# A change to a kernel

A Trainium2 kernel in raw Bass. Each change is traced through the code before it is run; then its result is given, and at the end why.

## The inputs

The reference program's inputs, by name, type and shape:

~~~text
x: float32 [32, 56, 256]
ctx_2048: float32 [32, 1500, 256]
mask_BxS2_ik0: int32 [32, 1500]
g_xattn: float32 [1]
g_ffn: float32 [1]
L0_xattn_Wq: float32 [256, 256]
L0_xattn_bq: float32 [256]
L0_xattn_Wk: float32 [256, 256]
L0_xattn_bk: float32 [256]
L0_xattn_Wv: float32 [256, 256]
L0_xattn_bv: float32 [256]
L0_xattn_Wo: float32 [256, 256]
L0_xattn_bo: float32 [256]
L0_xattn_ln_gamma: float32 [256]
L0_xattn_ln_beta: float32 [256]
L0_xattn_residual_scale: float32 []
L0_ffn_w_router: float32 [256, 8]
L0_ffn_w_fc: float32 [8, 256, 256]
L0_ffn_w_proj: float32 [8, 256, 256]
~~~

## The kernel

This version passes the check below. Parts that the changes do not touch are left out, as marked.

~~~python
import concourse.bass as bass
from concourse import mybir
from contextlib import ExitStack
B, S, D, T = 32, 56, 256, 1500
NH, HD = 16, 16
P = 128
KD = D // P
TC = 125
GC = 4
TG = TC * GC
NG = T // TG
NC = NG * GC
TOK = B * S
NP = B // 2
NS = NP - 2
PW = 2 * S
PG = 2 * NG
PC = 2 * NC
ST = 4
HS = NH // ST
HW = HS * HD
NE = 8
FT = 256
CAP = 1792
SH = 2
SL = SH * P
NU = (NS * PW * 2 + NE * (SL - 1)) // SL
UT = NU + NE
YR = 4
RR = 12 // SH
YS = 3
VW = HD + 1
PB = 6
UN = PC // 2
NW = 2 * NE
NB = 4
FILL = 10
CST = (P, NE, HS, KD, KD, PW, NE, NE * NE, CAP // SL, NU)
EPS = 1e-5
EXP_HI = 5.184705528587072e21
EXP_LO = 1.9287498479639178e-22
BIG = 3.0e38
FAR = 1.0e30
SCALE = HD ** -0.5
RES_SCALE_MAX = 0.3
def gated_cross_attention_moe(nc, a, slot_rows, slot_out, sums_dram, inv_dram, out):
    fp32, fp32r, i32, bf16 = mybir.dt.float32, mybir.dt.float32r, mybir.dt.int32, mybir.dt.bfloat16
    ALU = mybir.AluOpType
    ACT = mybir.ActivationFunctionType
    AX = mybir.AxisListType
    with ExitStack() as ctx:
        def sem(name):
            return ctx.enter_context(nc.semaphore(name))
        def sb(name, shape, dt=fp32, scope=ctx):
            return scope.enter_context(nc.sbuf_tensor(name, shape, dt))
        def plain(ap):
            return ap.bitcast(fp32)
        def wait(eng, s, value):
            if not isinstance(value, int) or value > 0:
                eng.wait_ge(s, value)
        def router_pair(i, q):
            if q == 3 and 2 <= i < NP - 1:
                return i - 2
            return NS - 1 if q == 1 and i == NP - 1 else None
        def ranked(i):
            return (NS - 2, NS - 1) if i == NP - 1 else (i - 3,) if i >= 3 else ()
        def squared(u):
            return h_sq[:, u % 2, 0:SH * D].rearrange("p (h d) -> p h d", h=SH)
        def shown(t, u):
            v = t[:, u % 2, :]
            return v[:, 0:SH * D] if u < NU else v.rearrange("p (m n) -> p m n", m=KD)[:, :, 0:2 * PW]
        def y_cols(i):
            return slice(i % YR * PW, (i % YR + 1) * PW)
        yT_hi = sb("yT_hi", [P, KD, YR * PW], fp32r)
        yT_lo = sb("yT_lo", [P, KD, YR * PW], fp32r)
        we_hi = sb("we_hi", [P, NW, KD, D], fp32r)
        we_lo = sb("we_lo", [P, NW, KD, D], fp32r)
        w_raw = sb("w_raw", [P, KD, D])
        wo = sb("wo", [P, KD, D])
        wr = sb("wr", [P, KD, NE])
        wr_2 = sb("wr_2", [P, KD, 2, NE], fp32r)
        cst = sb("cst", [P, sum(CST)])
        ident, rev_e, hmask, bk, bq, below_c, seg_c, upto_c, size_c, step_c = (cst[:, sum(CST[:i]):sum(CST[:i + 1])] for i in range(len(CST)))
        rowv = sb("rowv", [P, 4 * D + 3])
        bv, bo, gam, bet = (rowv[:, i * D:(i + 1) * D] for i in range(4))
        gates = rowv[:, 4 * D:4 * D + 3]
        tg = sb("tg", [P, 2])
        rs = sb("rs", [P, 1])
        logit = sb("logit", [P, NP, NE])
        below = sb("below", [P, PW], bf16)
        ones = sb("ones", [P, PW], bf16)
        pick_b = sb("pick_b", [P, 2, NE], bf16)
        cum_b = sb("cum_b", [P, 3, NE], bf16)
        hit = sb("hit", [P, 2, NE])
        pick = sb("pick", [P, NP, 2, NE])
        top = sb("top", [P, 2, NP])
        firstof = sb("firstof", [P, 2])
        place = sb("place", [P, 2, NE])
        spread = sb("spread", [P, NP, 2, NE])
        slot_f = sb("slot_f", [P, NS, 2])
        slot_i = sb("slot_i", [P, NS, 2], i32)
        back_f = sb("back_f", [P, NS, 2])
        back_i = sb("back_i", [P, NS, 2], i32)
        count = sb("count", [P, NE])
        more_c = sb("more_c", [P, NE, CAP // SL])
        upto = sb("upto", [P, NE, NE])
        tiles = sb("tiles", [P, NE])
        ends = sb("ends", [P, NE])
        begin = sb("begin", [P, NE])
        past = sb("past", [P, NU, NE])
        past_t = sb("past_t", [P, NU, NE])
        which = sb("which", [P, 4, NU])
        tab = sb("tab", [P, 2, NU], i32)
        e21 = sb("e21", [P, NP])
        pr1 = sb("pr1", [P, NP])
        pr2 = sb("pr2", [P, NP])
        w_tok = sb("w_tok", [P, 2, NE])
        acc = sb("acc", [P, NP, D])
        y_row = sb("y_row", [P, 2, D])
        zero_row = sb("zero_row", [P, D])
        held = [sb(f"held_{i}", [P, 1]) for i in range(3)]
        xq = sb("xq", [P, D])
        xn = sb("xn", [P, D])
        xr = sb("xr", [P, D])
        dlt = sb("dlt", [P, D])
        ctxo = sb("ctxo", [P, ST, PW])
        rec = sb("rec", [P, ST, PW])
        sums = sb("sums", [ST * ST * PW // HD, HD])
        mhalf = sb("mhalf", [P, 1])
        st6 = [sb(f"st6_{i}", [P, 6]) for i in range(3)]
        mv = [sb(f"mv_{i}", [P, 2]) for i in range(3)]
        var_e = [sb(f"var_e_{i}", [P, 1]) for i in range(3)]
        rstd = [sb(f"rstd_{i}", [P, 1]) for i in range(3)]
        att = ExitStack()
        wk_hi = sb("wk_hi", [P, KD, D], fp32r, scope=att)
        wk_lo = sb("wk_lo", [P, KD, D], fp32r, scope=att)
        wv_hi = sb("wv_hi", [P, KD, D], fp32r, scope=att)
        wv_lo = sb("wv_lo", [P, KD, D], fp32r, scope=att)
        wq = sb("wq", [P, KD, D], scope=att)
        m_bias = sb("m_bias", [P, B * NC], scope=att)
        xnT = sb("xnT", [P, KD, PW], scope=att)
        qT = sb("qT", [P, KD, PW], scope=att)
        raw = sb("raw", [P, 2, KD, TG], scope=att)
        c_hi = sb("c_hi", [P, 2, KD, TG], fp32r, scope=att)
        c_lo = sb("c_lo", [P, 2, KD, TG], fp32r, scope=att)
        kh = sb("kh", [P, 2, KD, TG], fp32r, scope=att)
        kl = sb("kl", [P, 2, KD, TG], fp32r, scope=att)
        vst = sb("vst", [P, 2, GC, NH, VW], scope=att)
        q_rnd = sb("q_rnd", [P, KD, S], fp32r, scope=att)
        q_rem = sb("q_rem", [P, KD, S], scope=att)
        q_hi = sb("q_hi", [P, 2, KD, HS, S], fp32r, scope=att)
        q_lo = sb("q_lo", [P, 2, KD, HS, S], fp32r, scope=att)
        early = ExitStack()
        wk = sb("wk", [P, KD, D], scope=early)
        wv = sb("wv", [P, KD, D], scope=early)
        mask_i = sb("mask_i", [P, B * NC], i32, scope=early)
        early.close()
        prob = sb("prob", [P, PB, NH * S], scope=att)
        att.close()
        ffn = ExitStack()
        rows = sb("rows", [P, RR, SH, D], scope=ffn)
        ys_hi = sb("ys_hi", [P, YS, KD, SL], fp32r, scope=ffn)
        ys_lo = sb("ys_lo", [P, YS, KD, SL], fp32r, scope=ffn)
# ... lines 164 to 166 left out
        h_lo = sb("h_lo", [P, NB, KD, FT], fp32r, scope=ffn)
        y2 = sb("y2", [P, NB, SH, D], scope=ffn)
        expert_out = sb("expert_out", [P, NS, 2, D], scope=ffn)
        ffn.close()
        sc_ps = ctx.enter_context(nc.psum_tensor("sc_ps", [P, 4, 512], fp32))
        k_ps = ctx.enter_context(nc.psum_tensor("k_ps", [P, KD, 512], fp32))
        v_ps = ctx.enter_context(nc.psum_tensor("v_ps", [P, 512], fp32))
        o_ps = ctx.enter_context(nc.psum_tensor("o_ps", [P, 512], fp32))
# ... lines 175 to 275 left out
        def bcast(ap, n):
            return ap.partition_broadcast(n)
        @block.sync
        def _(sp):
# ... lines 280 to 286 left out
            def load_group(n, s):
                wait(sp, ctx_split, KD * (n - 1))
                sp.dma_start(raw[:, s, :, :], a["ctxT"][bass.ds(n, 1)].squeeze(0)).then_inc(raw_in[s], 16)
            def gather_sums(i):
                sp.wait_ge(o_evac, 2 * i + 2)
                sp.dma_start(sums_dram, ctxo[HD:P:32, :, :].rearrange("q c n -> q (c n)")).then_inc(sums_out, 16)
                sp.wait_ge(sums_out, 16 * (i + 1))
                sp.dma_start(sums[:, :], sums_dram.rearrange("q (j k) -> (q j) k", k=HD)).then_inc(sums_in, 16)
            def spread_inverses(i):
                sp.wait_ge(rec_done, i + 1)
                sp.dma_start(inv_dram.rearrange("q (j k) -> (q j) k", k=HD), sums[:, :]).then_inc(inv_out, 16)
                sp.wait_ge(inv_out, 16 * (i + 1))
                wait(sp, op_done, i)
                for q in range(ST):
                    sp.dma_start(rec[q * 32:(q + 1) * 32, :, :].rearrange("p c n -> p (c n)"),
                                 inv_dram[q:q + 1, :].squeeze(0).partition_broadcast(32)).then_inc(inv_in, 16)
            def pack(i):
                sp.wait_ge(norm_done, i + 1)
                for q in range(ST):
                    sp.dma_start(rec[q * 32 + HD:q * 32 + 2 * HD, 0:ST:2, :],
                                 rec[q * 32:q * 32 + HD, 1:ST:2, :]).then_inc(packed, 16)
            def clear_slots(i):
                if i == 0:
                    sp.wait_ge(ones_done, 4)
                wait(sp, zeroed, 16 * i)
                sp.dma_start(slot_rows.rearrange("(e r) d -> r e d", r=CAP)[i * PW:(i + 1) * PW, :, :],
                             zero_row[0:PW, :].unsqueeze(1).to_broadcast([PW, NE, D])).then_inc(zeroed, 16)
            def pair(i):
                for q in range(PG):
                    if q == 4 and i > 0:
                        gather_sums(i - 1)
                    if i > 0 or q >= 2:
                        load_group(i * PG + q, q % 2)
                    if q == 2:
                        clear_slots(i)
                    if q == 4 and i > 0:
                        spread_inverses(i - 1)
                if i > 0:
                    pack(i - 1)
            for i in range(NP):
                pair(i)
            def load_slots(u):
                if u == 0:
                    sp.wait_ge(tab_done, 2)
                    sp.wait_ge(zeroed, 16 * NP)
                    for r in range(2):
                        sp.wait_ge(sent[r], 16 * NS)
                    sp.wait_ge(pv_done, B * NC)
                wait(sp, turned, u - RR + 1)
                row = sp.value_load(tab[0:1, 1, u:u + 1], min_val=0, max_val=NE * CAP - SL)
                sp.dma_start(rows[:, u % RR, :, :], slot_rows[bass.ds(row, SL), :].rearrange("(p h) d -> p h d", h=SH))\
                    .then_inc(rows_in[u % RR], 16)
            def store_slots(u):
                sp.wait_ge(y2_evac, u + 1)
                sp.dma_start(slot_out[u * SL:(u + 1) * SL, :].rearrange("(p h) d -> p h d", h=SH), y2[:, u % NB, :, :])\
                    .then_inc(y2_out[u % NB], 16)
            for u in range(RR):
# ... lines 344 to 346 left out
            for u in range(NU):
                store_slots(u)
                if u + RR < NU:
                    load_slots(u + RR)
                if u == 4 // SH:
                    pack(NP - 1)
            for f in range(NP // 2):
                if f < NS // 2:
                    sp.wait_ge(sum_done, 4 * f + 4)
                else:
                    sp.wait_ge(acc_done, 2 * NE)
                sp.dma_start(out[:, 2 * f:2 * f + 2, :], acc[0:PW, 2 * f:2 * f + 2, :]).then_inc(out_done, 16)
            sp.wait_ge(out_done, 16 * (NP // 2))
        @block.gpsimd
        def _(pool):
            pool.memset(mhalf[:, :], -0.5).then_inc(ones_done, 1)
            pool.memset(vst[:, :, :, :, HD:VW], 1.0).then_inc(ones_done, 1)
            pool.memset(zero_row[:, :], 0.0).then_inc(ones_done, 1)
            pool.memset(ones[:, :], 1.0).then_inc(ones_done, 1)
            pool.wait_ge(ones_done, 4)
            def inv_std(ln, i):
                pool.wait_ge(var_done[ln], i + 1)
                pool.tensor_tensor(rstd[ln][0:PW, :], var_e[ln][0:PW, :], mhalf[0:PW, :], ALU.pow)\
                    .then_inc(rstd_done[ln], 1)
            def x_plus_beta(i):
                pool.wait_ge(xr_in, 16 * i + 16)
                pool.tensor_tensor(xr[0:PW, :], xr[0:PW, :], bet[0:PW, :], ALU.add).then_inc(xb_done, 1)
            def expert_lo(i):
                pool.wait_ge(wehi_done, i + 1)
                pool.tensor_tensor(we_lo[:, bass.ds(i, 1), :, :].squeeze(1), w_raw[:, :, :],
                                   plain(we_hi[:, bass.ds(i, 1), :, :].squeeze(1)), ALU.subtract).then_inc(welo_done, 1)
            def send(j):
                pool.wait_ge(slot_done, j + 1)
                pool.wait_ge(zeroed, 16 * (j + 1))
                for r in range(2):
                    wait(pool, sent[r], 16 * j)
                    pool.indirect_dma_start(slot_rows[:, :], bass.IndirectOffsetOnAxis(ap=slot_i[0:PW, j, r:r + 1], axis=0),
                                            y_row[0:PW, j % 2, :], None).then_inc(sent[r], 16)
            def pair(i, first=False, late=False):
                expert_lo(i)
                if first:
                    inv_std(0, i + 1)
                if not late:
                    inv_std(0, i + 2)
                if not first:
                    x_plus_beta(i - 1)
                    inv_std(1, i - 1)
                for j in ranked(i):
                    send(j)
                if not first:
                    inv_std(2, i - 1)
            inv_std(0, 0)
            pool.wait_ge(scale_done, 4)
            pair(0, first=True)
            for i in range(1, NP - 2):
                pair(i)
            pair(NP - 2, late=True)
            pair(NP - 1, late=True)
            def fetch(j):
                for r in range(2):
                    pool.indirect_dma_start(expert_out[0:PW, j, r, :], None, slot_out[:, :],
                                            bass.IndirectOffsetOnAxis(ap=back_i[0:PW, j, r:r + 1], axis=0))\
                        .then_inc(expert_in[j][r], 16)
            x_plus_beta(NP - 1)
            inv_std(1, NP - 1)
            inv_std(2, NP - 1)
            pool.wait_ge(back_done, 1)
            for u in range(NU - NB, NU):
                pool.wait_ge(y2_out[u % NB], 16 * (u // NB + 1))
            for j in range(NS):
                fetch(j)
        @block.tensor
        def _(pe):
            def mm3(ps, w_h, w_l, m_h, m_l, first, last):
                pe.matmul(ps, w_h, m_h, start=first, stop=False)
                pe.matmul(ps, w_h, m_l, start=False, stop=False)
                return pe.matmul(ps, w_l, m_h, start=False, stop=last)
            def k_proj(n, m, s, side=None):
                if m == 0:
                    pe.wait_ge(ctx_split, KD * (n + 1))
                if side:
                    wait(pe, *side)
                wait(pe, k_lo, KD * (n - 1) + m + 1)
                ws = slice(m * P, (m + 1) * P)
                for k in range(KD):
                    last = mm3(k_ps[:, m, 0:TG], wk_hi[:, k, ws], wk_lo[:, k, ws], c_hi[:, s, k, :], c_lo[:, s, k, :],
                               k == 0, k == KD - 1)
                last.then_inc(kproj_done, 1)
            def v_proj(n, half, s):
                v_bank = first_v[half] if isinstance(n, int) and n == 0 else v_ps
                if v_bank is v_ps:
                    wait(pe, v_evac, 2 * n + half)
                for j in range(2):
                    cs = slice((2 * half + j) * TC, (2 * half + j + 1) * TC)
                    for k in range(KD):
                        last = mm3(v_bank[0:TC, j * D:(j + 1) * D], c_hi[:, s, k, cs], c_lo[:, s, k, cs],
                                   wv_hi[:, k, :], wv_lo[:, k, :], k == 0, k == KD - 1)
                last.then_inc(vproj_done, 1)
            def kv_terms(s, k):
                return ((wk_hi, c_hi[:, s, k, :]), (wk_hi, c_lo[:, s, k, :]), (wk_lo, c_hi[:, s, k, :])), \
                       ((c_hi[:, s, k, :], wv_hi), (c_hi[:, s, k, :], wv_lo), (c_lo[:, s, k, :], wv_hi))
            def kv_part(n, half, s, part, freed=()):
                if part == 0:
# ... lines 450 to 454 left out
                    wait(pe, v_evac, 2 * n + half)
                else:
                    pe.wait_ge(kpart_done, 2 * (n - 1) + half + 1)
                    pe.wait_ge(vpart_done, 2 * (n - 1) + half + 1)
# ... lines 459 to 474 left out
                if part == 0:
                    k_last.then_inc(kpart_done, 1)
                    v_last.then_inc(vpart_done, 1)
                else:
                    k_last.then_inc(kproj_done, 1)
                    v_last.then_inc(vproj_done, 1)
# ... lines 481 to 496 left out
            def pv(i, c):
# ... lines 498 to 503 left out
                for h in range(NH):
                    col, q = divmod(h, ST)
                    at = (h // HS % 2 * KD + h // (2 * HS)) * HS + h % HS
                    last = pe.matmul(o_ps[q * 32:q * 32 + VW, col * S:(col + 1) * S], vst[0:TC, c // GC % 2, c % GC, h, :],
                                     prob[0:TC, c % PB, at * S:(at + 1) * S], start=(c % NC == 0 and col == 0),
                                     stop=(c % NC == NC - 1), skip_group_check=True)
                last.then_inc(pv_done, 1)
            def x_transpose(i, bank=side_ps[0]):
                pe.wait_ge(xn_done, i + 1)
                for k in range(KD):
                    last = pe.transpose(bank[:, k * PW:(k + 1) * PW], xn[0:PW, k * P:(k + 1) * P], ident[0:PW, 0:PW])
                last.then_inc(xt_done, 1)
            def q_proj(i, bank=side_ps[0]):
                pe.wait_ge(xT_done, i + 1)
                for m in range(KD):
                    for k in range(KD):
                        last = pe.matmul(bank[:, m * PW:(m + 1) * PW], wq[:, k, m * P:(m + 1) * P], xnT[:, k, :],
                                         start=(k == 0), stop=(k == KD - 1))
                last.then_inc(qp_done, 1)
            def out_proj(i):
                pe.wait_ge(packed, 16 * ST * (i + 1))
                for k in range(KD):
                    last = pe.matmul(side_ps[1][0:PW, 0:D], rec[:, 2 * k, :], wo[:, k, :], start=(k == 0), stop=(k == KD - 1))
                last.then_inc(op_done, 1)
            def y_transpose(i):
                pe.wait_ge(y_done, i + 1)
                for k in range(KD):
                    last = pe.transpose(side_ps[1][:, k * PW:(k + 1) * PW], y_row[0:PW, i % 2, k * P:(k + 1) * P],
                                        ident[0:PW, 0:PW])
                last.then_inc(yt_done, 1)
            def router(i, bank):
                ts = y_cols(i)
                pe.matmul(bank[0:PW, :], yT_hi[:, 0, ts], wr_2[:, 0, :, :], start=True, stop=False, skip_group_check=True)
                for k in range(KD):
                    pe.matmul(bank[0:PW, 0:NE], yT_lo[:, k, ts], wr_2[:, k, 0, :], start=False, stop=False, skip_group_check=True)
                pe.matmul(bank[0:PW, :], yT_hi[:, 1, ts], wr_2[:, 1, :, :], start=False, stop=True, skip_group_check=True)\
                    .then_inc(lg_done, 1)
            def rank(i):
# ... lines 542 to 544 left out
                for j in js:
                    at = rank_ps[0:PW, j - js[0], :]
                    if j > 0:
                        pe.matmul(at, ones[0:PW, :], cum_b[0:PW, (j - 1) % 3, :], start=True, stop=False, skip_group_check=True)
                    last = pe.matmul(at, below[0:PW, :], pick_b[0:PW, j % 2, :], start=(j == 0), stop=True,
                                     skip_group_check=True)
                if i == NP - 1:
# ... lines 552 to 554 left out
            def pair(i):
# ... lines 556 to 568 left out
                for q in range(PG):
# ... lines 570 to 574 left out
                    if not (first and q == 0):
                        for d in range(GC, 0, -1):
                            pv(*((i, c - d) if q > 0 else (i - 1, PC - d)))
                    beside_pv(i, q, first, late, final)
                    if more:
# ... lines 580 to 594 left out
            def whole_lines(i):
                for _ in range(FILL // 2 if ranked(i) else FILL):
                    pe.sem_inc(pe_filler, 1)
            def beside_pv(i, q, first, late, final):
# ... lines 599 to 603 left out
                    rank(i)
                j = router_pair(i, q)
                if j is not None:
                    pe.wait_ge(ylo_done, j + 2)
                    pe.wait_ge(wr_split, 18)
                    router(j, logit_ps[0])
                if q == 3 and not final:
                    q_proj(i + 1)
                if q == 3 and not first:
                    out_proj(i - 1)
                if q == 5 and not late:
                    x_transpose(i + 2)
                if q == 5 and not first:
                    y_transpose(i - 1)
            pe.wait_ge(cst_in, 16)
            x_transpose(0, first_side)
            pe.wait_ge(wq_in, 16)
            q_proj(0, first_side)
            pe.wait_ge(wlo_done, 1)
            k_proj(0, 0, 0)
            k_proj(0, 1, 0)
            pe.wait_ge(wlo_done, 2)
            for half in range(2):
                v_proj(0, half, 0)
            pair(0)
            pe.wait_ge(wo_in, 16)
            for i in range(1, NP):
                pair(i)
            def turn(u):
                pe.wait_ge(rows_in[u % RR], 16 * (u // RR + 1))
                if u == 0:
                    pe.wait_ge(v_evac, NP * UN)
                wait(pe, yslo_done, u)
                for h in range(SH):
                    for k in range(KD):
                        last = pe.transpose(turn_ps[:, k, h * P:(h + 1) * P], rows[:, u % RR, h, k * P:(k + 1) * P], ident[:, :])
                last.then_inc(turned, 1)
            def hidden_turn(u):
                pe.wait_ge(sq_done, u + 1)
                if u == 0:
                    pe.wait_ge(k_lo, KD * NP * PG)
                wait(pe, hlo_done, u)
                for h in range(SH):
                    for k in range(KD):
                        last = pe.transpose(hturn_ps[:, k, h * P:(h + 1) * P], squared(u)[:, h, k * P:(k + 1) * P], ident[:, :])
                last.then_inc(hturned, 1)
            def expert_of(u):
                return pe.value_load(tab[0:1, 0, u:u + 1], min_val=0, max_val=2 * NE - 2) if u < NU else 2 * (u - NU)
            def moved(w, e2, k):
                return w[:, bass.ds(e2, 1), k, :].squeeze(1)
            def fc(u, e2):
                wait(pe, relu_done, u - 1)
                if u < NU:
                    pe.wait_ge(yslo_done, u + 1)
                    for h in range(SH):
                        ts = slice(h * P, (h + 1) * P)
                        for k in range(KD):
                            last = mm3(sc_ps[:, u % 2, h * D:(h + 1) * D], ys_hi[:, u % YS, k, ts], ys_lo[:, u % YS, k, ts],
                                       moved(we_hi, e2, k), moved(we_lo, e2, k), k == 0, k == KD - 1)
                else:
                    pe.wait_ge(ylo_done, NP + 1)
                    cs = slice(NS % YR * PW, (NS % YR + 2) * PW)
                    for m in range(KD):
                        ws = slice(m * P, (m + 1) * P)
                        for k in range(KD):
                            last = mm3(sc_ps[:, u % 2, m * FT:m * FT + 2 * PW], we_hi[:, e2, k, ws], we_lo[:, e2, k, ws],
                                       yT_hi[:, k, cs], yT_lo[:, k, cs], k == 0, k == KD - 1)
                last.then_inc(fc_done, 1)
            def proj(u, e2):
                n = P if u < NU else PW
                pe.wait_ge(hlo_done, u + 1)
                wait(pe, y2_evac, u - 1)
                for t in range(SH if u < NU else 2):
                    ts = slice(t * n, (t + 1) * n)
                    for k in range(KD):
                        last = mm3(sc_ps[0:n, 2 + u % 2, t * D:(t + 1) * D], h_hi[:, u % NB, k, ts], h_lo[:, u % NB, k, ts],
                                   moved(we_hi, e2 + 1, k), moved(we_lo, e2 + 1, k), k == 0, k == KD - 1)
                last.then_inc(y2_done, 1)
            pe.wait_ge(welo_done, NW)
            pe.wait_ge(tab_done, 2)
            for d in range(GC, 0, -1):
                pv(NP - 1, PC - d)
            turn(0)
            turn(1)
            pe.wait_ge(exp_done, B * NC)
            of = {}
            for u in range(UT):
                of[u] = expert_of(u)
                if u + 2 < NU:
                    turn(u + 2)
                fc(u, of[u])
                if 1 <= u <= NU:
                    hidden_turn(u - 1)
                if u >= 2:
                    proj(u - 2, of[u - 2])
                if u == 14 // SH:
                    pe.wait_ge(ylo_done, NP)
                    out_proj(NP - 1)
                if u == 22 // SH:
                    y_transpose(NP - 1)
                if u == 28 // SH:
                    pe.wait_ge(ylo_done, NP + 1)
                    for j in range(2):
                        router(NS + j, logit_ps[1][:, j * 2 * NE:(j + 1) * 2 * NE])
            for u in (UT - 2, UT - 1):
                proj(u, of[u])
        @block.scalar
        def _(act):
            def k_hi_evac(n, m, s):
                act.wait_ge(kproj_done, KD * n + m + 1)
                if m == 0:
                    wait(act, scores_done, GC * (n - 1))
                act.activation(kh[:, s, m, :], k_ps[:, m, 0:TG], ACT.Identity, bias=bk[:, m:m + 1]).then_inc(k_hi, 1)
            def ctx_high(n, s, count):
                act.wait_ge(raw_in[s], 16 * count)
                wait(act, kproj_done, KD * (n - 1))
                wait(act, vproj_done, 2 * (n - 1))
                act.activation(c_hi[:, s, :, :], raw[:, s, :, :], ACT.Copy).then_inc(ctx_hi, 1)
            def exps(i, c):
                n = i * PC + c
                act.wait_ge(scores_done, n + 1)
                wait(act, pv_done, n - PB + 1)
                act.activation(prob[0:TC, c % PB, :].rearrange("p (c n) -> p c n", c=2),
                               sc_ps[0:TC, 2 * (c % 2):2 * (c % 2) + 2, 0:NH * S // 2], ACT.Exp,
                               scale=SCALE, bias=m_bias[0:TC, bass.ds(n, 1)]).then_inc(exp_done, 1)
            def x_transposed(i, bank=side_ps[0]):
                act.wait_ge(xt_done, i + 1)
                wait(act, yt_done, i - 2)
                wait(act, qp_done, i)
                act.activation(xnT[:, :, :], bank[:, 0:KD * PW].rearrange("p (k n) -> p k n", k=KD),
                               ACT.Copy).then_inc(xT_done, 1)
            def y_transposed(i):
                act.wait_ge(yt_done, i + 1)
                act.activation(yT_hi[:, :, y_cols(i)], side_ps[1][:, 0:KD * PW].rearrange("p (k n) -> p k n", k=KD),
                               ACT.Copy).then_inc(yhi_done, 1)
            def load_matrix(i):
                wait(act, welo_done, i)
                act.dma_start(w_raw[:, :, :], a["we"][bass.ds(i, 1)].squeeze(0)).then_inc(wraw_in, 16)
            def expert_hi(i):
                act.wait_ge(wraw_in, 16 * i + 16)
                act.activation(we_hi[:, bass.ds(i, 1), :, :].squeeze(1), w_raw[:, :, :], ACT.Copy).then_inc(wehi_done, 1)
            def load_xq(i):
                wait(act, xn_done, i)
                act.dma_start(xq[0:PW, :], a["x"][bass.ds(i * PW, PW), :]).then_inc(xq_in, 16)
            def load_xr(i):
                wait(act, x1_done, i)
                act.dma_start(xr[0:PW, :], a["x"][bass.ds(i * PW, PW), :]).then_inc(xr_in, 16)
            def second_of_two(part):
                cols = slice(0, NS) if part == 0 else slice(NS, NP)
                act.wait_ge(diff_done, part + 1)
                act.activation(e21[0:PW, cols], e21[0:PW, cols], ACT.Exp).then_inc(e21_done, 1)
            def pair(i, first=False, late=False, final=False):
                for u in range(UN):
                    q, half = divmod(u, 2)
                    if first and u == 0:
                        load_xq(i + 1)
                    if u == 2 and not late:
                        load_xq(i + 2)
                    if u == 10:
                        load_xr(i)
                        if not final:
                            load_matrix(i + 1)
                    if half == 0 and not (final and q >= PG - 2):
                        ctx_high(i * PG + q + 2, q % 2, i * NG + q // 2 + 2)
                    if first and u == 2:
                        x_transposed(1)
                    if u == 10 and not late:
                        x_transposed(i + 2)
                    if u == 10 and not first:
                        y_transposed(i - 1)
                    exps(i, 2 * u)
                    if half == 1:
                        exps(i, 2 * u + 1)
                    if not (final and q == PG - 1):
                        k_hi_evac(i * PG + q + 1, half, (q + 1) % 2)
                    if half == 0:
                        exps(i, 2 * u + 1)
                    if u == 1:
                        expert_hi(i)
                    if u == 11 and final:
                        second_of_two(0)
            act.dma_start(xq[0:PW, :], a["x"][0:PW, :]).then_inc(xq_in, 16)
            act.dma_start(wk[:, :, :], a["wk"]).then_inc(wk_in, 16)
            act.dma_start(wq[:, :, :], a["wq"]).then_inc(wq_in, 16)
            act.dma_start(rowv[:, :], bcast(a["rows"], P)).then_inc(row_in, 16)
            ctx_high(0, 0, 1)
            x_transposed(0, first_side)
            for src, dst, arrived in ((wk, wk_hi, wk_in), (wv, wv_hi, wv_in)):
                act.wait_ge(arrived, 16)
                act.activation(dst[:, :, :], src[:, :, :], ACT.Copy).then_inc(whi_done, 1)
            ctx_high(1, 1, 1)
            act.wait_ge(row_in, 16)
            act.activation(tg[:, :], gates[:, 0:2], ACT.Tanh).then_inc(tanh_done, 1)
            load_matrix(0)
            act.wait_ge(cst_in, 16)
            for m in range(KD):
                k_hi_evac(0, m, 0)
            act.wait_ge(m_ready, 1)
            pair(0, first=True)
            for i in range(1, NP - 2):
                pair(i)
            pair(NP - 2, late=True)
            pair(NP - 1, late=True, final=True)
            def turned_high(u):
                act.wait_ge(turned, u + 1)
                wait(act, fc_done, u - YS + 1)
                act.activation(ys_hi[:, u % YS, :, :], turn_ps, ACT.Copy).then_inc(yshi_done, 1)
            def relu(u):
                act.wait_ge(fc_done, u + 1)
                wait(act, sq_done, u - 1)
                act.activation(shown(h_relu, u), shown(sc_ps, u), ACT.Relu).then_inc(relu_done, 1)
            def hidden_high(u):
                wait(act, y2_done, u - NB + 1)
                if u < NU:
                    act.wait_ge(hturned, u + 1)
                    act.activation(h_hi[:, u % NB, :, 0:SL], hturn_ps, ACT.Copy).then_inc(hhi_done, 1)
                else:
                    act.wait_ge(sq_done, u + 1)
                    act.activation(h_hi[:, u % NB, :, 0:PW * 2], shown(h_sq, u), ACT.Copy).then_inc(hhi_done, 1)
            turned_high(0)
            turned_high(1)
            for u in range(UT):
                if u + 2 < NU:
                    turned_high(u + 2)
                relu(u)
                if 1 <= u <= NU:
                    hidden_high(u - 1)
                if u >= NU:
                    hidden_high(u)
                if u == 22 // SH:
                    y_transposed(NP - 1)
                if u == 34 // SH:
                    second_of_two(1)
        @block.vector
        def _(dve):
            seq = [0]
            def then(ins):
                seq[0] += 1
                ins.then_inc(dve_seq, 1)
                dve.wait_ge(dve_seq, seq[0])
            def statistics(ln, i, src):
                dve.bn_stats(st6[ln][0:PW, :], src[0:PW, :]).then_inc(ln_step[ln], 1)
                dve.wait_ge(ln_step[ln], 2 * i + 1)
                dve.memset(held[ln][:, :], 0.0)
                dve.bn_aggr(mv[ln][0:PW, :], st6[ln][0:PW, :]).then_inc(ln_step[ln], 1)
                dve.wait_ge(ln_step[ln], 2 * i + 2)
                dve.tensor_scalar(var_e[ln][0:PW, :], mv[ln][0:PW, 1:2], EPS, None, ALU.add).then_inc(var_done[ln], 1)
            def normalised(ln, i, dst, src):
                dve.wait_ge(rstd_done[ln], i + 1)
                if ln == 0:
                    wait(dve, xt_done, i)
                return dve.tensor_scalar(dst[0:PW, :], src[0:PW, :], mv[ln][0:PW, 0:1], rstd[ln][0:PW, :],
                                         ALU.subtract, ALU.mult)
            def k_lo_evac(n, m, s):
                dve.wait_ge(k_hi, KD * n + m + 1)
                dve.scalar_tensor_tensor(kl[:, s, m, :], k_ps[:, m, 0:TG], bk[:, m:m + 1], plain(kh[:, s, m, :]),
                                         ALU.add, ALU.subtract).then_inc(k_lo, 1)
            def ctx_low(n, k, s):
                dve.wait_ge(ctx_hi, n + 1)
                dve.tensor_tensor(c_lo[:, s, k, :], raw[:, s, k, :], plain(c_hi[:, s, k, :]), ALU.subtract)\
                    .then_inc(ctx_split, 1)
            def v_evac_step(n, half, s):
                v_bank = first_v[half] if isinstance(n, int) and n == 0 else v_ps
                dve.wait_ge(vproj_done, 2 * n + half + 1)
                wait(dve, pv_done, (n - 2) * GC + 2 * half + 2)
                shape = [TC, 2, NH, HD]
                dve.tensor_tensor(vst[0:TC, s, 2 * half:2 * half + 2, :, 0:HD],
                                  v_bank[0:TC, :].rearrange("p (j h d) -> p j h d", j=2, h=NH),
                                  bv[0:TC, :].rearrange("p (h d) -> p h d", h=NH).unsqueeze(1).to_broadcast(shape),
                                  ALU.add).then_inc(v_evac, 1)
            def q_evac(i, bank=side_ps[0]):
                dve.wait_ge(qp_done, i + 1)
                wait(dve, op_done, i - 1)
                wait(dve, q_step, 4 * i)
                dve.tensor_tensor(qT[:, :, :], bank[:, 0:KD * PW].rearrange("p (m n) -> p m n", m=KD),
                                  bq[:, :].unsqueeze(2).to_broadcast([P, KD, PW]), ALU.add).then_inc(qT_done, 1)
            def q_split(i, b):
                n = 2 * i + b
                src = qT[:, :, b * S:(b + 1) * S]
                dve.wait_ge(qT_done, i + 1)
                wait(dve, q_ready, 2 * n)
                dve.tensor_copy(q_rnd[:, :, :], src).then_inc(q_step, 1)
                dve.wait_ge(q_step, 2 * n + 1)
                dve.tensor_tensor(q_rem[:, :, :], src, plain(q_rnd[:, :, :]), ALU.subtract).then_inc(q_step, 1)
            def q_high(i, b):
                n = 2 * i + b
                dve.wait_ge(q_step, 2 * n + 2)
                wait(dve, scores_done, NC * (n - 1))
                q_diagonal(q_hi, b, plain(q_rnd[:, :, :]))
            def q_low(i, b):
                dve.wait_ge(q_step, 2 * (2 * i + b) + 2)
                q_diagonal(q_lo, b, q_rem[:, :, :])
            def q_diagonal(dst, b, part):
                shape = [P, KD, HS, S]
                dve.tensor_tensor(dst[:, b, :, :, :], part.unsqueeze(2).to_broadcast(shape),
                                  hmask[:, :].unsqueeze(1).unsqueeze(3).to_broadcast(shape), ALU.mult).then_inc(q_ready, 1)
            def o_evac_step(i, b):
                dve.wait_ge(pv_done, NC * (2 * i + b + 1))
                if b == 0:
                    wait(dve, norm_done, i)
                dve.tensor_copy(ctxo[:, :, b * S:(b + 1) * S],
                                o_ps[:, 0:ST * S].rearrange("p (c n) -> p c n", c=ST)).then_inc(o_evac, 1)
            def inverse(i):
                dve.wait_ge(sums_in, 16 * (i + 1))
                dve.reciprocal(sums[:, :], sums[:, :]).then_inc(rec_done, 1)
            def divide(i):
                dve.wait_ge(inv_in, 16 * ST * (i + 1))
                dve.tensor_tensor(rec[:, :, :], ctxo[:, :, :], rec[:, :, :], ALU.mult).then_inc(norm_done, 1)
            def delta(i):
                dve.wait_ge(op_done, i + 1)
                dve.scalar_tensor_tensor(dlt[0:PW, :], side_ps[1][0:PW, 0:D], rs[0:PW, 0:1], bo[0:PW, :],
                                         ALU.mult, ALU.add).then_inc(dlt_evac, 1)
            def delta_statistics(i):
                dve.wait_ge(dlt_evac, i + 1)
                statistics(1, i, dlt)
            def x_after(i):
                normalised(1, i, dlt, dlt).then_inc(x1_step, 1)
                dve.wait_ge(x1_step, 2 * i + 1)
                dve.tensor_tensor(dlt[0:PW, :], dlt[0:PW, :], gam[0:PW, :], ALU.mult).then_inc(x1_step, 1)
                dve.wait_ge(x1_step, 2 * i + 2)
                dve.wait_ge(xb_done, i + 1)
                dve.tensor_tensor(acc[0:PW, i, :], dlt[0:PW, :], xr[0:PW, :], ALU.add).then_inc(x1_done, 1)
            def x_after_statistics(i):
                dve.wait_ge(x1_done, i + 1)
                statistics(2, i, acc[:, i, :])
            def y_rows(i):
                for r in range(2):
                    wait(dve, sent[r], 16 * (i - 1))
                normalised(2, i, y_row[:, i % 2, :], acc[:, i, :]).then_inc(y_done, 1)
            def y_low(i):
                dve.wait_ge(yhi_done, i + 1)
                dve.tensor_tensor(yT_lo[:, :, y_cols(i)], side_ps[1][:, 0:KD * PW].rearrange("p (k n) -> p k n", k=KD),
                                  plain(yT_hi[:, :, y_cols(i)]), ALU.subtract).then_inc(ylo_done, 1)
            def logits_evac(j, bank):
                dve.wait_ge(lg_done, j + 1)
                then(dve.tensor_copy(logit[0:PW, j, :], bank[0:PW, 0:NE]))
                dve.tensor_tensor(logit[0:PW, j, :], logit[0:PW, j, :], bank[0:PW, NE:2 * NE], ALU.add).then_inc(lg_evac, 1)
                dve.wait_ge(lg_evac, j + 1)
            def over_e(ap):
                return ap.to_broadcast([PW, NE])
            def largest(j, r):
                lg, best, ht = logit[0:PW, j, :], top[0:PW, r, j:j + 1], hit[0:PW, r, :]
                if r == 1:
                    then(dve.scalar_tensor_tensor(lg, pick[0:PW, j, 0, :], -BIG, lg, ALU.mult, ALU.add))
                then(dve.tensor_reduce(best, lg, AX.X, ALU.max))
                then(dve.tensor_tensor(ht, lg, over_e(best), ALU.is_equal))
                then(dve.tensor_tensor(ht, ht, rev_e[0:PW, :], ALU.mult))
                then(dve.tensor_reduce(firstof[0:PW, r:r + 1], ht, AX.X, ALU.max))
                then(dve.tensor_tensor(pick[0:PW, j, r, :], rev_e[0:PW, :], over_e(firstof[0:PW, r:r + 1]), ALU.is_equal))
            def picked_sum(j):
                wait(dve, rank_done, j - 1)
                dve.tensor_tensor(pick_b[0:PW, j % 2, :], pick[0:PW, j, 0, :], pick[0:PW, j, 1, :], ALU.add).then_inc(picked, 1)
                dve.wait_ge(picked, 2 * j + 1)
                if j == 0:
                    dve.tensor_copy(cum_b[0:PW, 0, :], pick_b[0:PW, 0, :]).then_inc(picked, 1)
                else:
                    dve.tensor_tensor(cum_b[0:PW, j % 3, :], cum_b[0:PW, (j - 1) % 3, :], pick_b[0:PW, j % 2, :], ALU.add)\
                        .then_inc(picked, 1)
                dve.wait_ge(picked, 2 * j + 2)
# ... lines 963 to 975 left out
            def tiles_of_experts():
                shape = [PW, NE, CAP // SL]
                then(dve.tensor_tensor(more_c[0:PW, :, :], count[0:PW, :].unsqueeze(2).to_broadcast(shape),
                                       size_c[0:PW, :].unsqueeze(1).to_broadcast(shape), ALU.is_gt))
                then(dve.tensor_reduce(tiles[0:PW, :], more_c[0:PW, :, :], AX.X, ALU.add))
                then(dve.tensor_tensor(upto[0:PW, :, :], upto_c[0:PW, :].rearrange("p (a b) -> p a b", b=NE),
                                       tiles[0:PW, :].unsqueeze(1).to_broadcast([PW, NE, NE]), ALU.mult))
                then(dve.tensor_reduce(ends[0:PW, :], upto[0:PW, :, :], AX.X, ALU.add))
# ... lines 984 to 998 left out
            def rows_back():
                then(dve.tensor_tensor(begin[0:PW, :], ends[0:PW, :], tiles[0:PW, :], ALU.subtract))
                then(dve.scalar_tensor_tensor(begin[0:PW, :], begin[0:PW, :], float(SL), seg_c[0:PW, :], ALU.mult, ALU.subtract))
                shape = [PW, 2 * NS, NE]
                sp_2 = spread[0:PW, 0:NS, :, :].rearrange("p j r e -> p (j r) e")
                then(dve.tensor_tensor(sp_2, pick[0:PW, 0:NS, :, :].rearrange("p j r e -> p (j r) e"),
                                       begin[0:PW, :].unsqueeze(1).to_broadcast(shape), ALU.mult))
                bf = back_f[0:PW, :, :].rearrange("p j r -> p (j r)")
                then(dve.tensor_reduce(bf, sp_2, AX.X, ALU.add))
                then(dve.tensor_tensor(bf, bf, slot_f[0:PW, :, :].rearrange("p j r -> p (j r)"), ALU.add))
                dve.tensor_copy(back_i[0:PW, :, :].rearrange("p j r -> p (j r)"), bf).then_inc(back_done, 1)
            def cols_of(part):
                return slice(0, NS) if part == 0 else slice(NS, NP)
            def route_difference(part):
                cols = cols_of(part)
                dve.tensor_tensor(e21[0:PW, cols], top[0:PW, 1, cols], top[0:PW, 0, cols], ALU.subtract).then_inc(diff_done, 1)
# ... lines 1015 to 1028 left out
            def clip(i, c):
                dve.wait_ge(exp_done, i * PC + c + 1)
                p = prob[0:TC, c % PB, :]
                dve.tensor_scalar(p, p, EXP_LO, EXP_HI, ALU.max, ALU.min).then_inc(clip_done, 1)
            def pair(i, first=False, late=False, final=False):
                for u in range(UN):
# ... lines 1035 to 1041 left out
                    if half == 0:
# ... lines 1043 to 1047 left out
                        clip(i, 2 * u + 1)
                    else:
                        clip(i, 2 * u)
                        clip(i, 2 * u + 1)
# ... lines 1052 to 1054 left out
            def x_statistics(i):
                dve.wait_ge(xq_in, 16 * (i + 1))
                statistics(0, i, xq)
# ... lines 1058 to 1142 left out
            dve.memset(o_ps[:, :], 0.0).then_inc(o_clear, 1)
            dve.memset(held[0][:, :], 0.0).then_inc(ylo_done, 1)
            for k in range(KD):
                ctx_low(1, k, 1)
            dve.wait_ge(tanh_done, 1)
            dve.tensor_scalar(rs[:, :], gates[:, 2:3], 0.0, RES_SCALE_MAX, ALU.max, ALU.min).then_inc(scale_done, 1)
            dve.wait_ge(scale_done, 1)
            for t, by in ((bo, rs[:, 0:1]), (gam, tg[:, 0:1]), (bet, tg[:, 0:1])):
                dve.tensor_scalar(t[:, :], t[:, :], by, None, ALU.mult).then_inc(scale_done, 1)
            dve.wait_ge(wr_split, 16)
            dve.tensor_copy(wr_2[:, :, 0, :], wr[:, :, :]).then_inc(wr_split, 1)
            dve.tensor_copy(below[:, :], below_c).then_inc(below_done, 1)
            dve.memset(cum_b[:, :, :], 0.0).then_inc(below_done, 1)
            dve.wait_ge(wr_split, 17)
            dve.tensor_tensor(wr_2[:, :, 1, :], wr[:, :, :], plain(wr_2[:, :, 0, :]), ALU.subtract).then_inc(wr_split, 1)
            dve.wait_ge(scale_done, 4)
            pair(0, first=True)
            for i in range(1, NP - 2):
                pair(i)
            pair(NP - 2, late=True)
            pair(NP - 1, late=True, final=True)
            def turned_low(u):
                dve.wait_ge(yshi_done, u + 1)
                dve.tensor_tensor(ys_lo[:, u % YS, :, :], turn_ps, plain(ys_hi[:, u % YS, :, :]), ALU.subtract)                    .then_inc(yslo_done, 1)
            def hidden_low(u):
                dve.wait_ge(hhi_done, u + 1)
                n = SL if u < NU else PW * 2
                dve.tensor_tensor(h_lo[:, u % NB, :, 0:n], hturn_ps if u < NU else shown(h_sq, u),
                                  plain(h_hi[:, u % NB, :, 0:n]), ALU.subtract).then_inc(hlo_done, 1)
            def square(u):
                dve.wait_ge(relu_done, u + 1)
                wait(dve, hturned, min(u - 1, NU))
                wait(dve, hlo_done, u - 1)
                dve.tensor_tensor(shown(h_sq, u), shown(h_relu, u), shown(h_relu, u), ALU.mult).then_inc(sq_done, 1)
            def take(u):
                dve.wait_ge(y2_done, u + 1)
                if u < NU:
                    wait(dve, y2_out[u % NB], 16 * (u // NB))
                    dve.tensor_copy(y2[:, u % NB, :, :], sc_ps[:, 2 + u % 2, 0:SH * D].rearrange("p (h d) -> p h d", h=SH))\
                        .then_inc(y2_evac, 1)
                    return
                e = u - NU
                for t in range(2):
                    if e > 0:
                        dve.wait_ge(acc_done, 2 * e - 1 + t)
                    total = acc[0:PW, NS + t, :]
                    dve.scalar_tensor_tensor(total, sc_ps[0:PW, 2 + u % 2, t * D:(t + 1) * D], w_tok[0:PW, t, e:e + 1], total,
                                                   ALU.mult, ALU.add).then_inc(acc_done, 1)
                dve.wait_ge(acc_done, 2 * e + 2)
                dve.sem_inc(y2_evac, 1)
            def beside_experts(at):
                if at == 0:
                    route_weights(0)
                    o_evac_step(NP - 1, 1)
                if at == 2:
                    inverse(NP - 1)
                if at == 4:
                    divide(NP - 1)
                if at == 7:
                    delta(NP - 1)
                    delta_statistics(NP - 1)
                if at == 8:
                    x_after(NP - 1)
                    x_after_statistics(NP - 1)
                if at == 9:
                    y_rows(NP - 1)
                if at == 12:
                    y_low(NP - 1)
                if at == 15:
                    for j in range(2):
                        logits_evac(NS + j, logit_ps[1][:, j * 2 * NE:(j + 1) * 2 * NE])
                    for j in range(2):
                        for r in range(2):
                            largest(NS + j, r)
                    route_difference(1)
                if at == 18:
                    route_weights(1)
            def combine(j):
                for r, weight in enumerate((pr1, pr2)):
                    dve.wait_ge(expert_in[j][r], 16)
                    wait(dve, sum_done, 2 * j + r)
                    dve.scalar_tensor_tensor(acc[0:PW, j, :], expert_out[0:PW, j, r, :], weight[0:PW, j:j + 1],
                                             acc[0:PW, j, :], ALU.mult, ALU.add).then_inc(sum_done, 1)
            turned_low(0)
            turned_low(1)
            for u in range(UT):
                if u + 2 < NU:
                    turned_low(u + 2)
                square(u)
                if 1 <= u <= NU:
                    hidden_low(u - 1)
                if u >= NU:
                    hidden_low(u)
                if u >= 2:
                    take(u - 2)
                if u * SH % 2 == 0:
                    beside_experts(u * SH // 2)
            take(UT - 2)
            take(UT - 1)
            for j in range(NS):
                combine(j)
def kernel(x, ctx_2048, mask_BxS2_ik0, g_xattn, g_ffn, L0_xattn_Wq, L0_xattn_bq, L0_xattn_Wk, L0_xattn_bk,
           L0_xattn_Wv, L0_xattn_bv, L0_xattn_Wo, L0_xattn_bo, L0_xattn_ln_gamma, L0_xattn_ln_beta,
           L0_xattn_residual_scale, L0_ffn_w_router, L0_ffn_w_fc, L0_ffn_w_proj):
    import numpy as np
    import concourse.bacc as bacc
    from concourse.bass_utils import run_bass_kernel_spmd
    def rows(w):
        w = np.asarray(w)
        w = w.reshape(w.shape[:-2] + (KD, P, w.shape[-1]))
        return np.ascontiguousarray(np.moveaxis(w, -3, -2))
    def row(v):
        return np.ascontiguousarray(np.asarray(v).reshape(1, -1))
    ctxT = np.asarray(ctx_2048).reshape(B * NG, TG, KD, P).transpose(0, 3, 2, 1)
    wo = np.ascontiguousarray(np.asarray(L0_xattn_Wo).T.reshape(KD, 2, ST, HD, D).transpose(2, 1, 3, 0, 4))
    r = np.arange(P)
    arrays = {
        "x": np.ascontiguousarray(np.asarray(x).reshape(TOK, D)),
        "ctxT": np.ascontiguousarray(ctxT),
        "mask": np.ascontiguousarray(np.asarray(mask_BxS2_ik0).reshape(B * NC, TC).T),
        "wk": rows(np.asarray(L0_xattn_Wk).T), "wv": rows(np.asarray(L0_xattn_Wv).T), "wq": rows(np.asarray(L0_xattn_Wq).T),
        "wo": wo.reshape(P, KD, D), "wr": rows(L0_ffn_w_router),
        "we": np.ascontiguousarray(np.stack([rows(L0_ffn_w_fc), rows(L0_ffn_w_proj)], 1).reshape(NW, P, KD, D)),
        "rows": np.concatenate([row(v) for v in (L0_xattn_bv, L0_xattn_bo, L0_xattn_ln_gamma, L0_xattn_ln_beta,
                                                 g_xattn, g_ffn, L0_xattn_residual_scale)], 1),
        "cst": np.ascontiguousarray(np.concatenate([
            np.eye(P, dtype=np.float32),
            np.tile(NE - np.arange(NE, dtype=np.float32), (P, 1)),
            (r[:, None] % HW // HD == np.arange(HS)[None, :]).astype(np.float32),
            np.asarray(L0_xattn_bk).reshape(KD, P).T, np.asarray(L0_xattn_bq).reshape(KD, P).T,
            (r[:, None] < np.arange(PW)[None, :]).astype(np.float32),
            np.tile(CAP * np.arange(NE, dtype=np.float32), (P, 1)),
            np.tile(np.tril(np.ones((NE, NE), dtype=np.float32)).reshape(1, -1), (P, 1)),
            np.tile(SL * np.arange(CAP // SL, dtype=np.float32), (P, 1)),
            np.tile(np.arange(NU, dtype=np.float32), (P, 1))], 1)),
    }
    nc = bacc.Bacc("TRN2", target_bir_lowering=False, num_devices=1)
    args = {k: nc.dram_tensor(f"in_{k}", v.shape, mybir.dt.from_np(v.dtype), kind="ExternalInput").ap()
            for k, v in arrays.items()}
    out = nc.dram_tensor("out_y", (PW, NP, D), mybir.dt.float32, kind="ExternalOutput").ap()
    slot_rows = nc.dram_tensor("slot_rows", (NE * CAP, D), mybir.dt.float32, kind="Internal").ap()
    slot_out = nc.dram_tensor("slot_out", (NU * SL, D), mybir.dt.float32, kind="Internal").ap()
    sums_dram = nc.dram_tensor("sums_scratch", (ST, ST * PW), mybir.dt.float32, kind="Internal").ap()
    inv_dram = nc.dram_tensor("inv_scratch", (ST, ST * PW), mybir.dt.float32, kind="Internal").ap()
    gated_cross_attention_moe(nc, args, slot_rows, slot_out, sums_dram, inv_dram, out)
    got = run_bass_kernel_spmd(nc, [{f"in_{k}": v for k, v in arrays.items()}], core_ids=[0])
    y = got.results[0]["out_y"]
    return np.ascontiguousarray(y.transpose(1, 0, 2)).reshape(B, S, D)
~~~

## The check

Each version is built for the chip and then run in the instruction-level simulator with its race detector on. The run must end, and the outputs must be finite and agree with the reference within bounds. A version can fail by a data race, a semaphore race, a deadlock, NaN or inf, wrong values, a read of memory that it has not written, or a refusal by the build. The simulator fills memory that was never written with NaN and refuses most reads of bytes that still belong to an earlier tile.

## Change 1, to the kernel above

~~~diff
--- before.py
+++ after.py
@@ -22,7 +22,7 @@
 NE = 8
 FT = 256
 CAP = 1792
-SH = 2
+SH = 1
 SL = SH * P
 NU = (NS * PW * 2 + NE * (SL - 1)) // SL
 UT = NU + NE
~~~

### Trace

1. The one hunk sets `SH` from 2 to 1. Derived values: `SL` 256→128; `NU` (3136+1016)//128 = 32, formerly 5176//256 = 20; `UT` 28→40; `RR` 6→12; `CAP // SL` 7→14. It touches `cst`, `more_c`, `past`, `which`, `tab`, `rows`, `ys_*`, `y2`, the `rows_in` indices, and all tail positions written with `// SH` or `u * SH`.

2. Is there space? Persistent tensors grow by 19+56+192+48+24 = 339 words, 1356 bytes. Summed in bytes, persistent is about 117648: `we_*` 65536, `acc` 16384, `yT_*` 7168, `rowv` 4108, `cst` 1496, and the rest. The `att` scope is 91840: weights 10240, `m_bias` 1536, `xnT`/`qT` 1792, five context buffers 40000, `vst` 8704, q buffers 8064, `prob` 21504. The total of 209488 lies under about 208 KiB (per the Trainium skill's SBUF page). About 600 bytes of alignment padding would still fit. The `ffn` scope shrinks.

3. Does the moved `ffn` overlay race with attention data? `rows` keeps its 12288 bytes, and `ys_hi` still starts at 12288. `load_slots(0)` waits `pv_done, B * NC`, which follows every exp, clip and V evacuation. `ys_hi`, `h_*` and `y2` are written downstream of `rows_in` and `turned`, so that wait closes the question.

4. Are the table sizes right? 14 thresholds of step 128 cover 1792, and 3136+8·127 bounds the tiles at 32. The host builds `size_c` and `step_c` from the same constants. The `tile_table` lines and the definitions of `turn_ps` and `hturn_ps` are left out; no verdict rests on them.

5. Do the rings hold? `rows` uses slot `u % 12` and waits `turned, u - 11`; load 12 waits for turned 1. `y2` slot 0 on its second use, u=4, waits `y2_out[0], 16`. The last stores, u=28..31, bring each semaphore to 128, which equals the pool's `16 * (u // NB + 1)`. They agree.

6. Could `pack(NP - 1)` hang? Sync reaches it at u=4 and waits for `norm_done` from `divide` at `at == 4`, vector iteration 8. That iteration takes 6, needing store 2, and lowers turn 10; loads through 16 are issued. PE needs `packed` only at u=14. No cycle appears there.

7. PE and vector positions next. `delta` is at=7, iteration 14, matching `out_proj` at 14. `y_rows` is iteration 18, `y_transpose` 22, `y_low` 24, the router 28, and the logits at=15, iteration 30. `second_of_two(1)` runs on scalar at 34, after `diff_done`. These scale with `SH` and stay in order.

8. The shared experts do not scale: they start at `u == NU`. Vector runs `take(u - 2)` in iteration u, so `take(32)` runs in iteration 34. Its operand is `w_tok[0:PW, t, e:e + 1]` with e=0. Who writes it first? Before the change, `take(20)` ran in iteration 22 and `route_weights(1)` at at=18, iteration 18. Now `if u * SH % 2 == 0: beside_experts(u * SH // 2)` puts at=18 at iteration 36. Within an iteration `take` also precedes `beside_experts`, so takes 32, 33 and 34 all come before it.

9. Could `w_tok` be filled by something earlier? The `route_weights` body is partly left out. Its values for pairs 14 and 15 depend on `largest(NS + j, r)` in iteration 30 and on the second exp of `e21`, part 1. `route_weights(0)` runs at iteration 0, before those picks exist. No printed line between 30 and 34 writes `w_tok`, and no printed memset does.

10. What does the read produce? `wait(dve, y2_out...)` is skipped for u≥NU, and nothing else makes vector stop: `take(32)` waits only `y2_done` 33, which PE reaches. The multiply uses NaN-filled `w_tok` and adds into `acc[0:PW, 14 + t, :]`, which is then stored to `out`. Later takes add on top and cannot clear it. The read and the later write are on the one vector engine, with `acc_done` waits between, so this is not first a race.

11. Weighing: space, rings, overlay and semaphores hold on the printed lines. The certain fault is `w_tok` consumed in iterations 34 to 36 before its producer in iteration 36. It is an unwritten operand, and would show as NaN in the `scalar_tensor_tensor` result. The forecast is failure by NaN, with the classification as an unwritten read the nearest alternative.

Verdict before the run: it produces NaN or inf (chance of passing: 5 in 100).

### Result

The version read memory that it had not written, or went out of bounds.

~~~text
RuntimeError: Attempt to read data for sbuf tensor w_tok (id: 46) accessed memory that's uninitialized
~~~

## Trying a fix

Step 8 found this: the message's `w_tok` is the operand of `take(32)` in iteration 34, while `route_weights(1)` stands at iteration 36. It must come by iteration 32, and `second_of_two(1)`, scalar iteration 34, must precede it, or vector would likely wait forever on `e21_done`.

~~~diff
--- before.py
+++ after.py
@@ -833,5 +833,5 @@
                 if u == 22 // SH:
                     y_transposed(NP - 1)
-                if u == 34 // SH:
+                if u == 32 // SH:
                     second_of_two(1)
         @block.vector
@@ -1216,5 +1216,5 @@
                             largest(NS + j, r)
                     route_difference(1)
-                if at == 18:
+                if at == 16:
                     route_weights(1)
             def combine(j):
~~~

The weights are now computed in vector iteration 32, two before `take(32)`. Scalar's exp follows `hidden_high(32)`, whose `sq_done` 33 vector gives earlier in iteration 32; `diff_done` comes from iteration 30, so no cycle appears. `hidden_low(33)` waits through scalar on `square(33)`, which orders the write before the read. Space and totals are unchanged. The left-out body of `route_weights` and later, so far unreached shared-expert work are the main risks. Chance of passing: 86 in 100.

The patched version passed the check.

The pass confirms that moving `route_weights(1)` to iteration 32 cures the order; the patched version was not run on a chip. That it waits on `e21_done` rests on left-out lines, and neither hunk was run alone. The patch gives up slack: the scalar exp now stands in the same-numbered iteration as its consumer, where it stood two earlier. Scalar iteration 31 would also do by the printed waits, since `diff_done` is raised in vector iteration 30.

## Why change 1 failed

The rule comes from the code: one in-order vector stream must compute the shared experts' weights before it consumes them. With `SH = 2`, `route_weights(1)` ran in iteration 18, ahead of `take(20)` in iteration 22, and that distance protected these lines. A chip would be harmed (not run): the operand would hold whatever bytes were there, and the products would go into `acc` and then `out`.

The trace in hindsight. The cause was right, but the predicted form was not; step 8 decided it. Steps 10 and 11 are false where they say "The multiply uses NaN-filled `w_tok`" and "would show as NaN": the simulator refused the read, so no product was formed. Step 11 did name the unwritten read as its nearest alternative. Step 9 is false where it says that the `route_weights` body is "partly left out": none of its definition is printed. The message settles the doubt that this left, and the pass of the patched version bears out the order. The 600 bytes of padding in step 2 had room: about 212,800 less its own total of 209488 leaves about 3,300 bytes, and the build accepted the space.

To carry over. When a tile-size constant changes, recount separately the events scheduled by scaled loop positions and those tied to the tile count plus a fixed number of experts, and check that each value is still written before its first consumer on the in-order engine. If a vector instruction would read never-written SBUF bytes, as here, expect this simulator to refuse the read before any NaN appears.
